# A change to a kernel

A Trainium2 kernel in Tile for eight cores. Each change is traced through the code before it is run; then its result is given, and at the end why.

## The inputs

From the reference program:

~~~python
kernel_name = 'mk_adaln_d1_jaxref_r8_ba7110'
~~~

The reference program's inputs, by name, type and shape, before any split over the cores:

~~~text
L0_attn_x: bfloat16 [1, 2048, 128]
L0_attn_w_qkv: bfloat16 [128, 16, 192]
L0_attn_w_out: bfloat16 [16, 64, 128]
L0_ffn_Wr: bfloat16 [8, 128]
L0_ffn_br: bfloat16 [8]
L0_ffn_W1: bfloat16 [8, 512, 128]
L0_ffn_b1: bfloat16 [8, 512]
L0_ffn_W2: bfloat16 [8, 128, 512]
L0_ffn_b2: bfloat16 [8, 128]
L0_c: bfloat16 [1, 128]
L0_wmod: bfloat16 [128, 768]
~~~

## The kernel

This version passes the check below. Lines that stand in the diff are not repeated here, as marked.

~~~python
# ... lines 1 to 3 stand in the diff
F32 = mybir.dt.float32
# ... lines 5 to 16 stand in the diff
        "L0_ffn_W2": (SHARD8, None, None),
    }
def kernel(tc, ins, outs):
    nc = tc.nc
    x = ins["L0_attn_x"]
    wqkv = ins["L0_attn_w_qkv"]
    wout = ins["L0_attn_w_out"]
    Wr, br = ins["L0_ffn_Wr"], ins["L0_ffn_br"]
# ... lines 25 to 31 stand in the diff
        tc.sbuf_pool(name="probs", bufs=4) as pp,
# ... lines 33 to 57 stand in the diff
        nc.sync.dma_start(out=w1n[:], in_=W1[0].rearrange("(c p) d -> p c d", p=128))
        w2n = cp.tile([128, 512], BF, name="w2n")
        nc.sync.dma_start(out=w2n[:], in_=W2[0])
        wo = cp.tile([128, 8, 128], BF, name="wo")
        nc.sync.dma_start(out=wo[:], in_=wout.rearrange("(r h) d e -> (h d) r e", h=2))
        b1n = cp.tile([32, 128], BF, name="b1n")
        nc.sync.dma_start(out=b1n[:], in_=b1.rearrange("e (c p) -> (e c) p", p=128))
        wrn = cp.tile([8, 128], BF, name="wrn")
        nc.sync.dma_start(out=wrn[:], in_=Wr[:, :])
        brn = cp.tile([1, 8], BF, name="brn")
# ... lines 68 to 315 stand in the diff
~~~

## The check

Each version is built for the chip and then run in the instruction-level simulator with its race detector on. The run must end, and the outputs must be finite and agree with the reference within bounds. A version can fail by a data race, a semaphore race, a deadlock, NaN or inf, wrong values, a read of memory that it has not written, or a refusal by the build. The simulator fills memory that was never written with NaN and refuses most reads of bytes that still belong to an earlier tile. Tile gives a tile its slot at its first write; tiles of one tag take their slots in the order in which the code first writes them, while other ready work may be reordered; a deadlock over slots is found when the kernel is built.

## Change 1, to the kernel above

~~~diff
--- before.py
+++ after.py
@@ -1,3 +1,4 @@
+from collections import deque
 import concourse.bass as bass
 import concourse.tile as tile
 from concourse import mybir
@@ -5,12 +6,16 @@
 BF = mybir.dt.bfloat16
 ALU = mybir.AluOpType
 ACT = mybir.ActivationFunctionType
+AX = mybir.AxisListType
+ET = mybir.EngineType
 GROUPS = [list(range(8))]
 SHARD8 = ("core_a", "core_b", "hbm")
 T = 2048
 CH = 512
 NCH = T // CH
 EPS = 1e-5
+QCHUNKS = [(0, 512), (512, 512), (1024, 512), (1536, 512)]
+PIECES = [(0, 1024), (1024, 1024)]
 def input_shard_spec():
     return {
         "L0_ffn_W1": (SHARD8, None, None),
@@ -25,7 +30,7 @@
     W1, b1, W2, b2 = ins["L0_ffn_W1"], ins["L0_ffn_b1"], ins["L0_ffn_W2"], ins["L0_ffn_b2"]
     c_in, wmod = ins["L0_c"], ins["L0_wmod"]
     out = outs[0]
-    PIECES = [(0, 1024), (1024, 1024)]
+    NP = len(PIECES)
     with (
         tc.sbuf_pool(name="const", bufs=1) as cp,
         tc.sbuf_pool(name="work", bufs=2) as wp,
@@ -33,25 +38,22 @@
         tc.psum_pool(name="psS", bufs=2) as psS,
         tc.psum_pool(name="psO", bufs=1) as psO,
         tc.psum_pool(name="psM", bufs=2) as psM,
+        tc.manual_schedule(engines={ET.PE, ET.DVE, ET.Activation, ET.Pool, ET.SP}),
     ):
+        nc.scalar.preload_act_table_set("natural_log_exp_and_others")
         wall = cp.tile([128, 8, 1024], BF, name="wall")
         orecv = [cp.tile([128, 8, n // 8], BF, name=f"orecv{i}") for i, (_, n) in enumerate(PIECES)]
         yrecv = [cp.tile([n // 8, 8, 128], BF, name=f"yrecv{i}") for i, (_, n) in enumerate(PIECES)]
-        pid_sp = nc.sync.partition_id()
-        xs = []
-        for c in range(NCH):
-            t = cp.tile([128, 4, 128], BF, name=f"xs{c}")
-            xs.append(t)
+        xs = [cp.tile([128, 4, 128], BF, name=f"xs{c}") for c in range(NCH)]
         xv = x[0].rearrange("(c p t) e -> c p t e", c=NCH, p=128)
+        cT = cp.tile([128, 1], BF, name="cT")
+        wm = cp.tile([128, 768], BF, name="wm")
+        wqn = cp.tile([128, 2, 3, 64], BF, name="wqn")
         nc.sync.dma_start(out=xs[0][:], in_=xv[0])
-        cT = cp.tile([128, 1], BF, name="cT")
         nc.scalar.dma_start(out=cT[:], in_=c_in.rearrange("o p -> p o"))
-        wm = cp.tile([128, 768], BF, name="wm")
-        nc.scalar.dma_start(out=wm[:], in_=wmod[:, :])
-        wqn = cp.tile([128, 2, 3, 64], BF, name="wqn")
-        nc.sync.dma_start(out=wqn[:].rearrange("e h s d -> e h (s d)"), in_=wqkv[:, bass.ds(pid_sp * 2, 2), :])
-        wq = cp.tile([128, 3, 2, 64], BF, name="wq")
-        nc.vector.tensor_copy(wq[:].rearrange("e s h d -> e h s d"), wqn[:])
+        nc.sync.dma_start(out=wm[:], in_=wmod[:, :])
+        pid_act = nc.scalar.partition_id()
+        nc.scalar.dma_start(out=wqn[:].rearrange("e h s d -> e h (s d)"), in_=wqkv[:, bass.ds(pid_act * 2, 2), :])
         for c in range(1, NCH):
             nc.sync.dma_start(out=xs[c][:], in_=xv[c])
         w1n = cp.tile([128, 4, 128], BF, name="w1n")
@@ -68,248 +70,411 @@
         nc.sync.dma_start(out=brn[:], in_=br[:].unsqueeze(0))
         b2n = cp.tile([1, 8, 128], BF, name="b2n")
         nc.sync.dma_start(out=b2n[:], in_=b2[:, :].unsqueeze(0))
+        pid_sp = nc.sync.partition_id()
         xown = []
         for i, (t0, n) in enumerate(PIECES):
             t = cp.tile([n // 8, 128], BF, name=f"xown{i}")
             nc.sync.dma_start(out=t[:], in_=x[0, bass.ds(pid_sp * (n // 8) + t0, n // 8), :])
             xown.append(t)
+        epsc = cp.tile([128, 1], F32, name="epsc")
+        nc.vector.memset(epsc[:], EPS)
+        mhalf = cp.tile([128, 4], F32, name="mhalf")
+        nc.vector.memset(mhalf[:], -0.5)
         identf = cp.tile([128, 128], F32, name="identf")
         nc.gpsimd.memset(identf[:], 1.0)
         nc.gpsimd.affine_select(out=identf[:], in_=identf[:], compare_op=ALU.is_equal, fill=0.0,
                                 base=0, pattern=[[1, 128]], channel_multiplier=-1)
         ident = cp.tile([128, 128], BF, name="ident")
-        nc.vector.tensor_copy(ident[:], identf[:])
+        nc.gpsimd.tensor_copy(ident[:], identf[:])
+        v = cp.tile([128, 16, 2, 65], BF, name="v")
+        nc.gpsimd.memset(v[:, :, :, 64:65], 1.0)
         onesf = cp.tile([128, 128], F32, name="onesf")
-        nc.vector.memset(onesf[:], 1.0)
+        nc.gpsimd.memset(onesf[:], 1.0)
         onerow = cp.tile([128, 128], BF, name="onerow")
-        nc.vector.memset(onerow[:], 0.0)
-        nc.vector.memset(onerow[0:1, :], 1.0)
-        epsc = cp.tile([128, 1], F32, name="epsc")
-        nc.vector.memset(epsc[:], EPS)
+        nc.gpsimd.memset(onerow[:], 0.0)
+        nc.gpsimd.memset(onerow[0:1, :], 1.0)
         desc8 = cp.tile([128, 8], F32, name="desc8")
         for e in range(8):
-            nc.vector.memset(desc8[:, e:e + 1], float(8 - e))
-        sg = cp.tile([128, 1], F32, name="sg")
-        nc.scalar.activation(sg[:], cT[:], ACT.Exp, scale=-1.0)
-        nc.vector.tensor_scalar_add(sg[:], sg[:], 1.0)
-        nc.vector.reciprocal(sg[:], sg[:])
-        sil = cp.tile([128, 1], F32, name="sil")
-        nc.vector.tensor_mul(sil[:], sg[:], cT[:])
-        sil2 = cp.tile([128, 2], BF, name="sil2")
-        nc.vector.tensor_copy(sil2[:, 0:1], sil[:])
-        nc.vector.tensor_sub(sil2[:, 1:2], sil[:], sil2[:, 0:1])
-        psm = psM.tile([128, 6, 2], F32, name="psmod", tag="m")
-        for j in range(6):
-            nc.tensor.matmul(psm[:, j, :], lhsT=wm[:, j * 128:(j + 1) * 128], rhs=sil2[:], start=True, stop=True)
-        mod2 = cp.tile([128, 6, 2], F32, name="mod2")
-        nc.vector.tensor_copy(mod2[:], psm[:])
+            nc.gpsimd.memset(desc8[:, e:e + 1], float(8 - e))
+        b2g = cp.tile([128, 8, 128], BF, name="b2g")
+        nc.gpsimd.memset(b2g[:], 0.0)
+        wq = cp.tile([128, 3, 2, 64], BF, name="wq")
         mod = cp.tile([128, 6], F32, name="mod")
-        nc.vector.tensor_add(mod[:], mod2[:, :, 0], mod2[:, :, 1])
         sc1 = cp.tile([128, 2], F32, name="sc1")
-        nc.vector.tensor_scalar_add(sc1[:], mod[:, 1::3], 1.0)
         gate = cp.tile([128, 2], F32, name="gate")
-        gmag = cp.tile([128, 2], F32, name="gmag")
-        gsgn = cp.tile([128, 2], F32, name="gsgn")
-        nc.vector.scalar_tensor_tensor(out=gmag[:], in0=mod[:, 2::3], scalar=-1.0, in1=mod[:, 2::3], op0=ALU.mult, op1=ALU.max)
-        nc.vector.tensor_scalar_max(gmag[:], gmag[:], 0.25)
-        nc.vector.tensor_scalar(gsgn[:], mod[:, 2::3], 0.0, 2.0, op0=ALU.is_ge, op1=ALU.mult)
-        nc.vector.scalar_tensor_tensor(out=gate[:], in0=gsgn[:], scalar=-1.0, in1=gmag[:], op0=ALU.add, op1=ALU.mult)
+        def modulation():
+            sg = cp.tile([128, 1], F32, name="sg")
+            nc.scalar.activation(sg[:], cT[:], ACT.Exp, scale=-1.0)
+            nc.vector.tensor_scalar_add(sg[:], sg[:], 1.0)
+            nc.vector.reciprocal(sg[:], sg[:])
+            sil = cp.tile([128, 1], F32, name="sil")
+            nc.vector.tensor_mul(sil[:], sg[:], cT[:])
+            sil2 = cp.tile([128, 2], BF, name="sil2")
+            nc.vector.tensor_copy(sil2[:, 0:1], sil[:])
+            nc.vector.tensor_sub(sil2[:, 1:2], sil[:], sil2[:, 0:1])
+            psm = psM.tile([128, 6, 2], F32, name="psmod", tag="m")
+            for j in range(6):
+                nc.tensor.matmul(psm[:, j, :], lhsT=wm[:, j * 128:(j + 1) * 128], rhs=sil2[:], start=True, stop=True)
+            yield
+            mod2 = cp.tile([128, 6, 2], F32, name="mod2")
+            nc.vector.tensor_copy(mod2[:], psm[:])
+            nc.vector.tensor_add(mod[:], mod2[:, :, 0], mod2[:, :, 1])
+            nc.vector.tensor_scalar_add(sc1[:], mod[:, 1::3], 1.0)
+            yield
+            gmag = cp.tile([128, 2], F32, name="gmag")
+            gsgn = cp.tile([128, 2], F32, name="gsgn")
+            nc.vector.scalar_tensor_tensor(out=gmag[:], in0=mod[:, 2::3], scalar=-1.0, in1=mod[:, 2::3],
+                                           op0=ALU.mult, op1=ALU.max)
+            nc.vector.tensor_scalar_max(gmag[:], gmag[:], 0.25)
+            nc.vector.tensor_scalar(gsgn[:], mod[:, 2::3], 0.0, 2.0, op0=ALU.is_ge, op1=ALU.mult)
+            nc.vector.scalar_tensor_tensor(out=gate[:], in0=gsgn[:], scalar=-1.0, in1=gmag[:],
+                                           op0=ALU.add, op1=ALU.mult)
         qT = cp.tile([128, T], BF, name="qT")
         kT = cp.tile([128, T], BF, name="kT")
-        v = cp.tile([128, 16, 2, 65], BF, name="v")
-        nc.vector.memset(v[:, :, :, 64:65], 1.0)
-        def ln_chunk(c):
+        ln = {}
+        def ln_stats(c, on_act):
             st = wp.tile([128, 4, 6], F32, name="st", tag="st")
             mv = wp.tile([128, 4, 2], F32, name="mv", tag="mv")
+            rs = wp.tile([128, 4], F32, name="rs", tag="rs")
             for t in range(4):
                 nc.vector.bn_stats(st[:, t, :], xs[c][:, t, :])
             for t in range(4):
                 nc.vector.bn_aggr(mv[:, t, :], st[:, t, :])
-            rs = wp.tile([128, 4], F32, name="rs", tag="rs")
-            nc.scalar.activation(rs[:], mv[:, :, 1], ACT.Ln, bias=epsc[:])
-            nc.scalar.activation(rs[:], rs[:], ACT.Exp, scale=-0.5)
+            if on_act:
+                nc.scalar.activation(rs[:], mv[:, :, 1], ACT.Ln, bias=epsc[:])
+                nc.scalar.activation(rs[:], rs[:], ACT.Exp, scale=-0.5)
+            else:
+                vr = wp.tile([128, 4], F32, name="vr", tag="vr")
+                nc.vector.tensor_scalar_add(vr[:], mv[:, :, 1], EPS)
+                nc.gpsimd.tensor_tensor(out=rs[:], in0=vr[:], in1=mhalf[:], op=ALU.pow)
+            ln[c] = (mv, rs)
+        def evac(eng, o, i):
+            if eng == "a":
+                nc.scalar.copy(o, i)
+            else:
+                nc.vector.tensor_copy(o, i)
+        def qkv(c, early, engs="vvvv"):
+            mv, rs = ln[c]
             xn = wp.tile([128, 4, 128], BF, name="xn", tag="xn")
+            if early:
+                nm = wp.tile([128, 4], F32, name="nm", tag="nm")
+                nc.vector.scalar_tensor_tensor(out=nm[:], in0=mv[:, :, 0], scalar=-1.0, in1=rs[:], op0=ALU.mult, op1=ALU.mult)
             for t in range(4):
-                nc.vector.tensor_scalar(xn[:, t, :], xs[c][:, t, :], mv[:, t, 0:1], rs[:, t:t + 1],
-                                        op0=ALU.subtract, op1=ALU.mult)
+                if early and t >= 2:
+                    nc.scalar.activation(xn[:, t, :], xs[c][:, t, :], ACT.Identity, bias=nm[:, t:t + 1], scale=rs[:, t:t + 1])
+                else:
+                    nc.vector.tensor_scalar(xn[:, t, :], xs[c][:, t, :], mv[:, t, 0:1], rs[:, t:t + 1],
+                                            op0=ALU.subtract, op1=ALU.mult)
+            yield
             pst = psM.tile([128, 4, 128], BF, name="pst", tag="m")
             for t in range(4):
                 nc.tensor.transpose(pst[:, t, :], xn[:, t, :], ident[:])
+            yield
             hT = wp.tile([128, 512], BF, name="hT", tag="hT")
-            nc.vector.tensor_scalar(hT[:].rearrange("e (p t) -> e t p", t=4), pst[:], sc1[:, 0:1], mod[:, 0:1],
-                                    op0=ALU.mult, op1=ALU.add)
+            ho = hT[:].rearrange("e (p t) -> e t p", t=4)
+            if engs[0] == "a":
+                nc.scalar.activation(ho, pst[:], ACT.Identity, bias=mod[:, 0:1], scale=sc1[:, 0:1])
+            else:
+                nc.vector.tensor_scalar(ho, pst[:], sc1[:, 0:1], mod[:, 0:1], op0=ALU.mult, op1=ALU.add)
+            yield
             cs = slice(c * CH, (c + 1) * CH)
-            for off, dst in ((0, qT), (1, kT)):
+            for w, dst in ((1, kT), (0, qT)):
                 ps = psM.tile([128, 512], F32, name="psqk", tag="m")
-                nc.tensor.matmul(ps[:], lhsT=wq[:, off, :, :].rearrange("e h d -> e (h d)"), rhs=hT[:], start=True, stop=True)
-                nc.vector.tensor_copy(dst[:, cs], ps[:])
+                nc.tensor.matmul(ps[:], lhsT=wq[:, w, :, :].rearrange("e h d -> e (h d)"), rhs=hT[:], start=True, stop=True)
+                evac(engs[1 + w], dst[:, cs], ps[:])
+                yield
             psv = psM.tile([128, 4, 2, 64], F32, name="psv", tag="m")
             for t in range(4):
-                nc.tensor.matmul(psv[:, t, :, :].rearrange("p h d -> p (h d)"), lhsT=hT[:, t * 128:(t + 1) * 128], rhs=wq[:, 2, :, :].rearrange("e h d -> e (h d)"),
-                                 start=True, stop=True)
-            nc.vector.tensor_copy(v[:, c * 4:(c + 1) * 4, :, 0:64], psv[:])
-        rinv = cp.tile([128, 16, 2], F32, name="rinv")
-        oT = cp.tile([128, T], BF, name="oT")
-        def attn_chunk(c):
-            acc = [psO.tile([128, 4, 65], F32, name=f"acc{h}", tag=f"acc{h}") for h in range(2)]
-            units = [[(j, 0, 0, 512)] for j in range(4 * c)]
-            units += [[(4 * c, 0, 0, 512)], [(4 * c + 1, 0, 1, 384)],
-                      [(4 * c + 2, 0, 2, 256), (4 * c + 3, 256, 3, 128)]]
-            first = [True, True]
-            for u in units:
-                s = psS.tile([128, 2, 512], F32, name="s", tag="S")
-                p = pp.tile([128, 2, 512], BF, name="p", tag="p")
-                wtot = sum(w for *_, w in u)
-                for (j, so, t0, w) in u:
-                    for h in range(2):
-                        hs = slice(h * 64, h * 64 + 64)
-                        q0 = c * CH + t0 * 128
-                        nc.tensor.matmul(s[:, h, so:so + w], lhsT=kT[hs, j * 128:(j + 1) * 128],
-                                         rhs=qT[hs, q0:q0 + w], start=True, stop=True)
-                nc.scalar.activation(p[:, :, 0:wtot], s[:, :, 0:wtot], ACT.Exp, scale=0.125)
-                for (j, so, t0, w) in u:
-                    if j >= 4 * c:
-                        nc.gpsimd.affine_select(out=p[:, :, so:so + 128], in_=p[:, :, so:so + 128],
-                                                compare_op=ALU.is_ge, fill=0.0, base=0,
-                                                pattern=[[0, 2], [1, 128]], channel_multiplier=-1)
-                for (j, so, t0, w) in u:
-                    for t in range(t0, 4):
-                        for h in range(2):
-                            o = so + (t - t0) * 128
-                            nc.tensor.matmul(acc[h][:, t, :], lhsT=p[:, h, o:o + 128], rhs=v[:, j, h, :],
-                                             start=first[h], stop=(j == 4 * c + 3), skip_group_check=True)
-                            first[h] = False
-            on = wp.tile([128, 4, 2, 64], BF, name="on", tag="on")
-            for h in range(2):
-                ri = rinv[:, c * 4:(c + 1) * 4, h]
-                nc.vector.reciprocal(ri, acc[h][:, :, 64])
-                nc.vector.tensor_tensor(out=on[:, :, h, :], in0=acc[h][:, :, 0:64],
-                                        in1=ri.unsqueeze(2).to_broadcast([128, 4, 64]), op=ALU.mult)
-            pst = psM.tile([128, 4, 128], BF, name="psto", tag="m")
-            for t in range(4):
-                nc.tensor.transpose(pst[:, t, :], on[:, t, :, :].rearrange("p h d -> p (h d)"), ident[:])
-            nc.vector.tensor_copy(oT[:, c * CH:(c + 1) * CH], pst[:].rearrange("p t q -> p (t q)"))
-        with tc.collective(replica_groups=GROUPS,
-                           shared_outs=[wall[:]] + [t[:] for t in orecv] + [t[:] for t in yrecv],
-                           sems=1 + 2 * len(PIECES)) as cc:
-            ln_chunk(0)
-            wown = cp.tile([128, 1024], BF, name="wown")
-            w2g = cp.tile([128, 512], BF, name="w2g")
+                nc.tensor.matmul(psv[:, t, :, :].rearrange("p h d -> p (h d)"), lhsT=hT[:, t * 128:(t + 1) * 128],
+                                 rhs=wq[:, 2, :, :].rearrange("e h d -> e (h d)"), start=True, stop=True)
+            yield
+            evac(engs[3], v[:, c * 4:(c + 1) * 4, :, 0:64], psv[:])
+        def ln_qkv(c):
+            ln_stats(c, False)
+            yield
+            yield
+            yield from qkv(c, False)
+        wown = cp.tile([128, 1024], BF, name="wown")
+        w2g = cp.tile([128, 512], BF, name="w2g")
+        b1T = cp.tile([128, 32], F32, name="b1T")
+        wrT = cp.tile([128, 8], F32, name="wrT")
+        wog = cp.tile([128, 8, 128], BF, name="wog")
+        brB = cp.tile([128, 8], F32, name="brB")
+        gB = [cp.tile([128, 128], F32, name=f"gB{g}") for g in range(2)]
+        def weights(cc):
             nc.gpsimd.tensor_scalar_mul(w2g[:], w2n[:], gate[:, 1:2])
             psw = psM.tile([128, 4, 128], BF, name="psw1", tag="m")
             for k in range(4):
                 nc.tensor.transpose(psw[:, k, :], w1n[:, k, :], ident[:])
+            yield
             nc.vector.tensor_copy(wown[:, 0:512], psw[:].rearrange("p a b -> p (a b)"))
+            yield
             psw = psM.tile([128, 4, 128], BF, name="psw2", tag="m")
             for k in range(4):
                 nc.tensor.transpose(psw[:, k, :], w2g[:, k * 128:(k + 1) * 128], ident[:])
+            yield
             nc.vector.tensor_copy(wown[:, 512:1024], psw[:].rearrange("p a b -> p (a b)"))
+            yield
             inc = cc.remote_dma_broadcast_einops(wall[:], wown[:], remote_sem=cc.sems[0], repeat="R p f -> S p R f")
             cc.wait_inc(cc.sems[0], inc, acquire=[wall[:]])
+            yield
+        def tables():
+            dgs = []
+            for g in range(2):
+                dg = wp.tile([128, 128], F32, name="dg", tag="dg")
+                nc.vector.tensor_scalar_mul(dg[:], identf[:], gate[:, g:g + 1])
+                dgs.append(dg)
+            yield
+            for g in range(2):
+                psg = psM.tile([128, 128], F32, name="psg", tag="m")
+                nc.tensor.matmul(psg[:], lhsT=onesf[:], rhs=dgs[g][:], start=True, stop=True)
+                yield
+                nc.vector.tensor_copy(gB[g][:], psg[:])
+                yield
+            nc.gpsimd.tensor_tensor(out=wog[:], in0=wo[:], in1=gB[0][:].unsqueeze(1).to_broadcast([128, 8, 128]),
+                                    op=ALU.mult)
             psb = psM.tile([128, 64], BF, name="psb", tag="m")
             nc.tensor.transpose(psb[:, 0:32], b1n[:], ident[0:32, 0:32])
-            b1T = cp.tile([128, 32], F32, name="b1T")
+            yield
             nc.vector.tensor_copy(b1T[:], psb[:, 0:32])
             psb = psM.tile([128, 64], BF, name="psb2", tag="m")
             nc.tensor.transpose(psb[:, 0:8], wrn[:], ident[0:8, 0:8])
-            wrT = cp.tile([128, 8], F32, name="wrT")
+            yield
             nc.vector.tensor_copy(wrT[:], psb[:, 0:8])
-            gB = []
-            for g in range(2):
-                dg = wp.tile([128, 128], F32, name="dg", tag="dg")
-                nc.vector.tensor_scalar_mul(dg[:], identf[:], gate[:, g:g + 1])
-                psg = psM.tile([128, 128], F32, name="psg", tag="m")
-                nc.tensor.matmul(psg[:], lhsT=onesf[:], rhs=dg[:], start=True, stop=True)
-                t = cp.tile([128, 128], F32, name=f"gB{g}")
-                nc.vector.tensor_copy(t[:], psg[:])
-                gB.append(t)
-            wog = cp.tile([128, 8, 128], BF, name="wog")
-            nc.gpsimd.tensor_tensor(out=wog[:], in0=wo[:], in1=gB[0][:].unsqueeze(1).to_broadcast([128, 8, 128]),
-                                    op=ALU.mult)
-            b2g = cp.tile([128, 8, 128], BF, name="b2g")
-            nc.gpsimd.memset(b2g[:], 0.0)
+            brf = cp.tile([1, 8], F32, name="brf")
+            nc.vector.tensor_copy(brf[:], brn[:])
             nc.vector.tensor_tensor(out=b2g[0:1, :, :], in0=b2n[:],
                                     in1=gB[1][0:1, :].unsqueeze(1).to_broadcast([1, 8, 128]), op=ALU.mult)
-            brf = cp.tile([1, 8], F32, name="brf")
-            nc.vector.tensor_copy(brf[:], brn[:])
+            yield
             psr = psM.tile([128, 8], F32, name="psbr", tag="m")
             nc.tensor.matmul(psr[:], lhsT=onesf[0:1, :], rhs=brf[:], start=True, stop=True)
-            brB = cp.tile([128, 8], F32, name="brB")
+            yield
             nc.vector.tensor_copy(brB[:], psr[:])
-            def piece(i, tail):
-                t0, n = PIECES[i]
-                m = n // 8
-                inc = cc.remote_dma_broadcast_einops(
-                    orecv[i][:], oT[:, t0:t0 + n].rearrange("p (s f) -> p s f", s=8),
-                    remote_sem=cc.sems[1 + 2 * i], rearrange="R p S f -> S p R f")
-                cc.wait_inc(cc.sems[1 + 2 * i], inc, acquire=[orecv[i][:]])
-                psx = psM.tile([128, 128], F32, name="psx", tag="m")
-                for r in range(8):
-                    nc.tensor.matmul(psx[0:m, :], lhsT=orecv[i][:, r, :], rhs=wog[:, r, :], start=(r == 0), stop=(r == 7))
-                x2 = wp.tile([128, 128], F32, name="x2", tag="x2")
-                nc.vector.tensor_add(x2[0:m, :], psx[0:m, :], xown[i][:])
-                st = wp.tile([128, 6], F32, name="st2", tag="st2")
-                mv = wp.tile([128, 2], F32, name="mv2", tag="mv2")
-                rs = wp.tile([128, 1], F32, name="rs2", tag="rs2")
-                nc.vector.bn_stats(st[0:m, :], x2[0:m, :])
-                nc.vector.bn_aggr(mv[0:m, :], st[0:m, :])
+        rinv = cp.tile([128, 16, 2], F32, name="rinv")
+        oT = cp.tile([128, T], BF, name="oT")
+        def chunk_units(q0, n):
+            kd = q0 // 128
+            segs = [(kd + i, i, n - 128 * i) for i in range(n // 128)] + [(j, 0, n) for j in range(kd)]
+            units = []
+            while segs:
+                u, used = [], 0
+                for sg in list(segs):
+                    if used + sg[2] <= 512:
+                        u.append((sg[0], used, sg[1], sg[2]))
+                        used += sg[2]
+                        segs.remove(sg)
+                units.append((u, used))
+            return units
+        steps = []
+        for ci, (q0, n) in enumerate(QCHUNKS):
+            us = chunk_units(q0, n)
+            for ui, (u, used) in enumerate(us):
+                steps.append((ci, u, used, ui == 0, ui == len(us) - 1))
+        S, P, ACC = {}, {}, {}
+        def qk(i):
+            ci, u, used, _, _ = steps[i]
+            s = psS.tile([128, 2, 512], F32, name="s", tag="S")
+            for (j, so, t0, w) in u:
+                for h in range(2):
+                    hs = slice(h * 64, h * 64 + 64)
+                    q0 = QCHUNKS[ci][0] + t0 * 128
+                    nc.tensor.matmul(s[:, h, so:so + w], lhsT=kT[hs, j * 128:(j + 1) * 128],
+                                     rhs=qT[hs, q0:q0 + w], start=True, stop=True)
+            S[i] = s
+        def ex(i):
+            ci, u, used, _, _ = steps[i]
+            p = pp.tile([128, 2, 512], BF, name="p", tag="p")
+            nc.scalar.activation(p[:, :, 0:used], S[i][:, :, 0:used], ACT.Exp, scale=0.125)
+            for (j, so, t0, w) in u:
+                if j >= QCHUNKS[ci][0] // 128:
+                    nc.gpsimd.affine_select(out=p[:, :, so:so + 128], in_=p[:, :, so:so + 128],
+                                            compare_op=ALU.is_ge, fill=0.0, base=0,
+                                            pattern=[[0, 2], [1, 128]], channel_multiplier=-1)
+            P[i] = p
+        def pv(i):
+            ci, u, used, fst, lst = steps[i]
+            nt = QCHUNKS[ci][1] // 128
+            if fst:
+                ACC[ci] = [psO.tile([128, 4, 65], F32, name=f"acc{h}", tag=f"acc{h}") for h in range(2)]
+            acc = ACC[ci]
+            mms = [(j, so + (t - t0) * 128, t, h) for (j, so, t0, w) in u for t in range(t0, nt) for h in range(2)]
+            for k, (j, o, t, h) in enumerate(mms):
+                nc.tensor.matmul(acc[h][:, t, :], lhsT=P[i][:, h, o:o + 128], rhs=v[:, j, h, :],
+                                 start=fst and k < 2, stop=lst and k >= len(mms) - 2, skip_group_check=True)
+        def normalise(ci):
+            q0, n = QCHUNKS[ci]
+            nt, k0 = n // 128, q0 // 128
+            on = wp.tile([128, 4, 2, 64], BF, name="on", tag="on")
+            for h in range(2):
+                ri = rinv[:, k0:k0 + nt, h]
+                nc.vector.reciprocal(ri, ACC[ci][h][:, 0:nt, 64])
+                nc.vector.tensor_tensor(out=on[:, 0:nt, h, :], in0=ACC[ci][h][:, 0:nt, 0:64],
+                                        in1=ri.unsqueeze(2).to_broadcast([128, nt, 64]), op=ALU.mult)
+            return on
+        def out_T(ci, on):
+            q0, n = QCHUNKS[ci]
+            nt = n // 128
+            pst = psM.tile([128, 4, 128], BF, name="psto", tag="m")
+            for t in range(nt):
+                nc.tensor.transpose(pst[:, t, :], on[:, t, :, :].rearrange("p h d -> p (h d)"), ident[:])
+            yield
+            nc.vector.tensor_copy(oT[:, q0:q0 + n], pst[:, 0:nt, :].rearrange("p t q -> p (t q)"))
+            yield
+        def piece(cc, i, tail):
+            t0, n = PIECES[i]
+            m = n // 8
+            inc = cc.remote_dma_broadcast_einops(
+                orecv[i][:], oT[:, t0:t0 + n].rearrange("p (s f) -> p s f", s=8),
+                remote_sem=cc.sems[1 + 2 * i], rearrange="R p S f -> S p R f")
+            cc.wait_inc(cc.sems[1 + 2 * i], inc, acquire=[orecv[i][:]])
+            yield
+            yield
+            psx = psM.tile([128, 128], F32, name="psx", tag="m")
+            for r in range(8):
+                nc.tensor.matmul(psx[0:m, :], lhsT=orecv[i][:, r, :], rhs=wog[:, r, :], start=(r == 0), stop=(r == 7))
+                if r == 3:
+                    yield
+            yield
+            x2 = wp.tile([128, 128], F32, name="x2", tag="x2")
+            nc.vector.tensor_add(x2[0:m, :], psx[0:m, :], xown[i][:])
+            st = wp.tile([128, 6], F32, name="st2", tag="st2")
+            mv = wp.tile([128, 2], F32, name="mv2", tag="mv2")
+            rs = wp.tile([128, 1], F32, name="rs2", tag="rs2")
+            nc.vector.bn_stats(st[0:m, :], x2[0:m, :])
+            nc.vector.bn_aggr(mv[0:m, :], st[0:m, :])
+            if tail:
                 nc.scalar.activation(rs[0:m, :], mv[0:m, 1:2], ACT.Ln, bias=epsc[0:m, :])
                 nc.scalar.activation(rs[0:m, :], rs[0:m, :], ACT.Exp, scale=-0.5)
-                xn = wp.tile([128, 128], F32, name="xn2", tag="xn2")
-                nc.vector.tensor_scalar(xn[0:m, :], x2[0:m, :], mv[0:m, 0:1], rs[0:m, 0:1], op0=ALU.subtract, op1=ALU.mult)
-                pst = psM.tile([128, 128], F32, name="pst2", tag="m")
-                nc.tensor.transpose(pst[:, 0:m], xn[0:m, :], identf[0:m, 0:m])
-                h2 = wp.tile([128, 128], BF, name="h2", tag="h2")
-                nc.vector.tensor_scalar(h2[:, 0:m], pst[:, 0:m], sc1[:, 1:2], mod[:, 3:4], op0=ALU.mult, op1=ALU.add)
-                h2f = wp.tile([128, 128], F32, name="h2f", tag="h2f")
-                nc.vector.tensor_scalar(h2f[:, 0:m], pst[:, 0:m], sc1[:, 1:2], mod[:, 3:4], op0=ALU.mult, op1=ALU.add)
-                psl = psM.tile([128, 8], F32, name="psl", tag="m")
-                nc.tensor.matmul(psl[0:m, :], lhsT=h2f[:, 0:m], rhs=wrT[:], start=True, stop=True)
-                lg = wp.tile([128, 8], F32, name="lg", tag="lg")
-                nc.vector.tensor_add(lg[0:m, :], psl[0:m, :], brB[0:m, :])
-                mx = wp.tile([128, 2], F32, name="mx", tag="mx")
-                nc.vector.reduce_max(mx[0:m, 0:1], lg[0:m, :], axis=mybir.AxisListType.X)
-                sc = wp.tile([128, 8], F32, name="sc", tag="sc")
-                nc.vector.scalar_tensor_tensor(out=sc[0:m, :], in0=lg[0:m, :], scalar=mx[0:m, 0:1], in1=desc8[0:m, :],
-                                               op0=ALU.is_ge, op1=ALU.mult)
-                nc.vector.reduce_max(mx[0:m, 1:2], sc[0:m, :], axis=mybir.AxisListType.X)
-                oh = wp.tile([128, 8], F32, name="oh", tag="oh")
-                nc.vector.tensor_scalar(oh[0:m, :], sc[0:m, :], mx[0:m, 1:2], None, op0=ALU.is_equal)
-                prev = x2
-                for e in range(8):
-                    psz = psM.tile([128, 4, 128], F32, name="psz", tag="m")
-                    for k in range(4):
-                        nc.tensor.matmul(psz[:, k, 0:m], lhsT=wall[:, e, k * 128:(k + 1) * 128], rhs=h2[:, 0:m],
-                                         start=True, stop=True)
-                    hz = wp.tile([128, 4, 128], BF, name="hz", tag="hz")
-                    for k in range(4):
-                        bb = b1T[:, e * 4 + k:e * 4 + k + 1]
-                        if tail and k % 2:
-                            nc.scalar.activation(hz[:, k, 0:m], psz[:, k, 0:m], ACT.Relu, bias=bb)
-                        else:
-                            nc.vector.tensor_scalar(hz[:, k, 0:m], psz[:, k, 0:m], bb, 0.0, op0=ALU.add, op1=ALU.max)
-                    psy = psM.tile([128, 128], F32, name="psy", tag="m")
-                    for k in range(4):
-                        nc.tensor.matmul(psy[0:m, :], lhsT=hz[:, k, 0:m], rhs=wall[:, e, 512 + k * 128:512 + (k + 1) * 128],
-                                         start=(k == 0), stop=False)
-                    nc.tensor.matmul(psy[0:m, :], lhsT=onerow[:, 0:m], rhs=b2g[:, e, :], start=False, stop=True)
-                    if e < 7:
-                        ya = wp.tile([128, 128], F32, name="ya", tag="ya")
+            else:
+                vr = wp.tile([128, 1], F32, name="vr2", tag="vr2")
+                nc.vector.tensor_scalar_add(vr[0:m, :], mv[0:m, 1:2], EPS)
+                nc.gpsimd.tensor_tensor(out=rs[0:m, :], in0=vr[0:m, :], in1=mhalf[0:m, 0:1], op=ALU.pow)
+            yield
+            xn = wp.tile([128, 128], F32, name="xn2", tag="xn2")
+            nc.vector.tensor_scalar(xn[0:m, :], x2[0:m, :], mv[0:m, 0:1], rs[0:m, 0:1], op0=ALU.subtract, op1=ALU.mult)
+            yield
+            pst = psM.tile([128, 128], F32, name="pst2", tag="m")
+            nc.tensor.transpose(pst[:, 0:m], xn[0:m, :], identf[0:m, 0:m])
+            yield
+            h2 = wp.tile([128, 128], BF, name="h2", tag="h2")
+            nc.vector.tensor_scalar(h2[:, 0:m], pst[:, 0:m], sc1[:, 1:2], mod[:, 3:4], op0=ALU.mult, op1=ALU.add)
+            h2f = wp.tile([128, 128], F32, name="h2f", tag="h2f")
+            nc.vector.tensor_scalar(h2f[:, 0:m], pst[:, 0:m], sc1[:, 1:2], mod[:, 3:4], op0=ALU.mult, op1=ALU.add)
+            yield
+            def zmm(e):
+                if tail:
+                    zt = psS.tile([128, 2, 512], F32, name="ztail", tag="S")[:, 0, :].rearrange("p (k t) -> p k t", k=4)
+                else:
+                    zt = psM.tile([128, 4, 128], F32, name="psz", tag="m")
+                for k in range(4):
+                    nc.tensor.matmul(zt[:, k, 0:m], lhsT=wall[:, e, k * 128:(k + 1) * 128], rhs=h2[:, 0:m],
+                                     start=True, stop=True)
+                return zt
+            def relu(e, zt):
+                hz = wp.tile([128, 4, 128], BF, name="hz", tag="hz")
+                for k in range(4):
+                    bb = b1T[:, e * 4 + k:e * 4 + k + 1]
+                    if tail and k >= 2:
+                        nc.scalar.activation(hz[:, k, 0:m], zt[:, k, 0:m], ACT.Relu, bias=bb)
                     else:
-                        ya = wp.tile([128, 128], BF, name="yo", tag="yo")
-                    nc.vector.scalar_tensor_tensor(out=ya[0:m, :], in0=psy[0:m, :], scalar=oh[0:m, e:e + 1], in1=prev[0:m, :],
-                                                   op0=ALU.mult, op1=ALU.add)
-                    prev = ya
-                inc = cc.remote_dma_broadcast_einops(yrecv[i][:], prev[0:m, :], remote_sem=cc.sems[2 + 2 * i],
-                                                     repeat="R p e -> S p R e")
-                cc.wait_inc(cc.sems[2 + 2 * i], inc, acquire=[yrecv[i][:]])
-                nc.sync.dma_start(out=out[0, t0:t0 + n, :].rearrange("(r p) e -> p r e", r=8), in_=yrecv[i][:])
-            attn_chunk(0)
-            ln_chunk(1)
-            attn_chunk(1)
-            ln_chunk(2)
-            ln_chunk(3)
-            attn_chunk(2)
-            piece(0, False)
-            attn_chunk(3)
-            piece(1, True)
+                        nc.vector.tensor_scalar(hz[:, k, 0:m], zt[:, k, 0:m], bb, 0.0, op0=ALU.add, op1=ALU.max)
+                return hz
+            psl = psM.tile([128, 8], F32, name="psl", tag="m")
+            nc.tensor.matmul(psl[0:m, :], lhsT=h2f[:, 0:m], rhs=wrT[:], start=True, stop=True)
+            zt = zmm(0)
+            yield
+            lg = wp.tile([128, 8], F32, name="lg", tag="lg")
+            nc.vector.tensor_add(lg[0:m, :], psl[0:m, :], brB[0:m, :])
+            hz = relu(0, zt)
+            zt = zmm(1)
+            yield
+            mx = wp.tile([128, 2], F32, name="mx", tag="mx")
+            nc.vector.reduce_max(mx[0:m, 0:1], lg[0:m, :], axis=AX.X)
+            sc = wp.tile([128, 8], F32, name="sc", tag="sc")
+            nc.vector.scalar_tensor_tensor(out=sc[0:m, :], in0=lg[0:m, :], scalar=mx[0:m, 0:1], in1=desc8[0:m, :],
+                                           op0=ALU.is_ge, op1=ALU.mult)
+            nc.vector.reduce_max(mx[0:m, 1:2], sc[0:m, :], axis=AX.X)
+            oh = wp.tile([128, 8], F32, name="oh", tag="oh")
+            nc.vector.tensor_scalar(oh[0:m, :], sc[0:m, :], mx[0:m, 1:2], None, op0=ALU.is_equal)
+            prev = x2
+            for e in range(8):
+                if e < 7:
+                    hzn = relu(e + 1, zt)
+                    yield
+                psy = psM.tile([128, 128], F32, name="psy", tag="m")
+                for k in range(4):
+                    nc.tensor.matmul(psy[0:m, :], lhsT=hz[:, k, 0:m], rhs=wall[:, e, 512 + k * 128:512 + (k + 1) * 128],
+                                     start=(k == 0), stop=False)
+                nc.tensor.matmul(psy[0:m, :], lhsT=onerow[:, 0:m], rhs=b2g[:, e, :], start=False, stop=True)
+                if e < 6:
+                    zt = zmm(e + 2)
+                ya = wp.tile([128, 128], F32 if e < 7 else BF, name="ya", tag="ya" if e < 7 else "yo")
+                yield
+                nc.vector.scalar_tensor_tensor(out=ya[0:m, :], in0=psy[0:m, :], scalar=oh[0:m, e:e + 1], in1=prev[0:m, :],
+                                               op0=ALU.mult, op1=ALU.add)
+                prev = ya
+                hz = hzn
+            inc = cc.remote_dma_broadcast_einops(yrecv[i][:], prev[0:m, :], remote_sem=cc.sems[2 + 2 * i],
+                                                 repeat="R p e -> S p R e")
+            cc.wait_inc(cc.sems[2 + 2 * i], inc, acquire=[yrecv[i][:]])
+            nc.sync.dma_start(out=out[0, t0:t0 + n, :].rearrange("(r p) e -> p r e", r=8), in_=yrecv[i][:])
+        def run(g):
+            for _ in g:
+                pass
+        with tc.collective(replica_groups=GROUPS,
+                           shared_outs=[wall[:]] + [t[:] for t in orecv] + [t[:] for t in yrecv],
+                           sems=1 + 2 * NP) as cc:
+            mg = modulation()
+            ln_stats(0, True)
+            next(mg)
+            g0 = qkv(0, True, "vava")
+            next(g0)
+            nc.vector.tensor_copy(wq[:].rearrange("e s h d -> e h s d"), wqn[:])
+            next(g0)
+            next(mg)
+            run(g0)
+            ln_stats(1, True)
+            g1 = qkv(1, True, "avav")
+            side = [g1, mg]
+            g2, g3 = ln_qkv(2), ln_qkv(3)
+            queue = deque([g2, tables(), weights(cc), g3])
+            WIDTH = 2
+            ready = {1: g1, 2: g2, 3: g3}
+            def advance():
+                while len(side) < WIDTH and queue:
+                    side.append(queue.popleft())
+                for g in list(side):
+                    try:
+                        next(g)
+                    except StopIteration:
+                        side.remove(g)
+            N = len(steps)
+            done_tokens = 0
+            pi = 0
+            qk(0)
+            for i in range(N):
+                ex(i)
+                if i + 1 < N:
+                    if steps[i + 1][3]:
+                        need = QCHUNKS[steps[i + 1][0]][0] // CH
+                        gen = ready.get(need)
+                        while gen in side or gen in queue:
+                            advance()
+                    qk(i + 1)
+                if i >= 1:
+                    pv(i - 1)
+                    if steps[i - 1][4]:
+                        ci = steps[i - 1][0]
+                        on = normalise(ci)
+                        queue.appendleft(out_T(ci, on))
+                        done_tokens += QCHUNKS[ci][1]
+                        if pi < NP and sum(PIECES[pi]) == done_tokens:
+                            queue.insert(1, piece(cc, pi, False))
+                            pi += 1
+                advance()
+            pv(N - 1)
+            on = normalise(steps[N - 1][0])
+            queue.append(out_T(steps[N - 1][0], on))
+            while side or queue:
+                advance()
+            run(piece(cc, NP - 1, True))
~~~

### Trace

1. The diff, in order.
 - Imports, `AX`, `ET`, `QCHUNKS` (four of 512) and module-level `PIECES`, with the same values.
 - `tc.manual_schedule(...)` for five engines, and an activation table preload.
 - Input DMAs reordered; `wqn` now goes through ACT, and the `wq` copy moves later.
 - Constants move to Pool; `mhalf` is new.
 - `modulation`, `ln_stats`, `qkv`, `weights`, `tables`, `out_T` and `piece` become generators; psM tag `m` keeps 2 slots.
 - Attention becomes 36 steps `qk`/`ex`/`pv` on tags `S` (2), `p` (4) and `acc0/1` (1).
 - The tail piece puts its `zt` into tag `S`.
 - A driver with `side`, `queue` and `WIDTH = 2` interleaves the generators.

2. PSUM space. `s` is 2×512 fp32, 4 KiB, so two slots take 4 banks. acc0 and acc1 (4×65×4 = 1040 B) take one bank each, and psM takes two. The sum is 8, exactly the banks there are. `ztail` has the shape of `s`, and `[:, 0, :]` is one 2 KiB bank.

3. Attention units. For n = 512, `segs` starts (kd,0,512), (kd+1,1,384), (kd+2,2,256), (kd+3,3,128), then kd full blocks. Greedy packing gives [512], [384+128], [256], then one unit per full block. The counts are 3, 7, 11 and 15, so steps 0–2, 3–9, 10–20 and 21–35. In [384+128] the second segment has so = 384, t0 = 3, and `p[:, :, 384:512]` is its masked diagonal. Every score matmul stays within one 512-column half.

4. Are the accumulators started correctly? `start=fst and k < 2` marks t=0,h=0 and t=0,h=1, one per acc bank. The first unit spans t = 0..3, so t = 1..3 meet cleared bits and overwrite. The Trainium skill's PSUM page says a matmul without the start flag overwrites where the bit is clear and adds where it is set. Later units add onto all of these. This holds.

5. Slots in the attention loop. `qk(i+1)` needs the slot of S[i-1], whose reader `ex(i-1)` was emitted a trip earlier. `acc` for the next chunk is first written in the `pv` after `normalise` was emitted. `p` has 4 slots and at most two live units. No cycle here.

6. Prologue. `ln_stats(0)`, then `next(mg)` writes `psm`; `next(g0)` writes `xn`; `wq` is copied; `next(g0)` writes `pst`. Two `m` tiles are live. `next(mg)` reads `psm` and writes `mod`, `sc1`; then `run(g0)` reads `pst`. Later `kT`, `qT` and `psv` tiles are each evacuated before another is needed. With "vava", w=1 picks index 2 (v), w=0 index 1 (a), and v picks index 3 (a). All are PSUM reads by DVE or ACT.

7. Does the driver ever emit a read before its write? Count `next` calls to exhaustion: g1 7, mg 1 more, g2 and g3 9, tables 10, weights 6, out_T 3.
 - i=0: g1(1); mg ends and `gate` is written. i=1: g1(2), g2(1).
 - i=2: chunk 1 needs g1: five advances bring g1 to 7 (ends) and g2 to 6; then g2(7), tables(1).
 - i=3: out_T(0) goes to the front; g2(8), tables(2). i=4: g2 ends, tables(3). i=5..7: tables(4..6), out_T(0) ends.
 - i=8, 9: tables(7,8), weights(1,2). At i=9 chunk 2 needs g2, which is finished.
 `gate` precedes both tables and weights, and each chunk's q, k and v precede their use.

8. The suspicious spot is `queue.insert(1, piece(cc, pi, False))`. If out_T(1) and the piece entered `side` in the same advance, out_T would emit only transposes before the piece broadcasts `oT[:, 0:1024]`, whose second half would be unwritten. Does it occur? At i=10, `done_tokens` is 1024 = sum((0,1024)), and the queue is out_T(1), piece, g3; side is full: tables(9), weights(3). i=11: tables ends, weights(4). i=12: out_T(1) takes the only free place; weights(5), out_T(1) step 1. i=13: weights ends, out_T(1) step 2 copies into `oT`. i=14: the piece enters behind it and only then broadcasts. `wall`, `wog`, `b1T`, `wrT`, `brB` and `b2g` are all emitted by then. The danger is real in form but these counts miss it.

9. psM slots beside the piece. i=15: piece(2), g3(1). i=16: `psx` opens, closed by `x2` at i=18 before g3 opens `pst`; i=19: g3 reads it. At i=20 chunk 3 needs g3, so: piece `pst2` with g3's k; piece reads `pst2`, g3's q; then piece opens `psl` and `zt`, and g3 opens `psv`, a third tile. Is it a deadlock? PE stands at `psv`; the next DVE work is `lg`, reading `psl`, then `relu(0)`, reading `zt`, neither needing PE beyond that point. `psl` frees, `psv` proceeds, `zmm(1)` takes the slot of `zt`, and g3 evacuates `psv`. No cycle.

10. out_T(2) enters beside the piece at i≥21. If `psy` and `zmm(e+2)` are live when `psto` is opened, the next DVE work reads `psy`. If `psto` is opened first, `zmm` waits on `psto`, whose copy is emitted in the same advance without DVE work on that `zmm` ahead of it. Both resolve. out_T(3) is queued only after the loop, when the piece has ended, and runs alone.

11. Expert pipeline. Entering e=0: hz=relu(0), zt=zmm(1). Trip 0: hzn=relu(1), psy(0), zt=zmm(2). Trip 3: relu(4) on zmm(4), psy(3), zmm(5). Trip 6: relu(7) on zmm(7), no new zmm. Trip 7: hz is relu(7). hz(e+1) reuses the slot of hz(e-1), whose matmuls were emitted the trip before. `ya` needs two slots and has two.

12. The last piece. The condition for pi=1 would need 2048 tokens inside the loop, but the last `pv` is outside, so it is not emitted twice. The queue drains, out_T(3) writes columns 1536–2047, then `run(piece(cc, NP - 1, True))` uses sems 3 and 4 of five. Tail `zt` reads split between DVE and ACT lie in one bank; the framework orders same-bank engine pairs.

13. New operands. Pool's `pow` takes SBUF fp32 `vr` and `mhalf`, both written; no Pool operand is in PSUM. (var+eps)^-0.5 equals the former Ln/Exp. `nm` = -mean·rs makes the Identity form match. The Trainium skill does not say whether Pool accepts `pow`. SBUF growth is a few small tiles.

14. Collectives: each send precedes its wait in emission, the order is the same on all cores, and each has its own semaphore. Fixed engine order adds stalls but no cycle found.

15. Forecast: a pass. The riskiest access is the piece's broadcast of `oT`, closed by `nc.vector.tensor_copy(oT[:, q0:q0 + n], ...)` emitted one advance earlier. What remains uncertain is builder acceptance of the fixed schedule and of `pow`.

Verdict before the run: it passes the check (chance of passing: 80 in 100).

### Result

The version passed the check.

## Why change 1 passed

A near version read memory that it had not written, or went out of bounds:

~~~text
concourse.bass_interp.WorkerFailure: Worker process crashed during simulation: 1 (exit code 1), 2 (exit code 1), 3 (exit code 1), 4 (exit code 1), 5 (exit code 1), 6 (exit code 1), 7 (exit code 1), 8 (exit code 1)
Worker 1 raised RuntimeError: Attempt to read data for sbuf tensor kT_188 (id: 41) accessed memory that's uninitialized
(The other workers' errors are in this exception's `raised`, and on stderr.)
~~~

From that version to this one:

~~~diff
--- before.py
+++ after.py
@@ -437,6 +437,8 @@
             g1 = qkv(1, True, "avav")
             side = [g1, mg]
-            queue = deque([ln_qkv(2), tables(), weights(cc), ln_qkv(3)])
+            g2, g3 = ln_qkv(2), ln_qkv(3)
+            queue = deque([g2, tables(), weights(cc), g3])
             WIDTH = 2
+            ready = {1: g1, 2: g2, 3: g3}
             def advance():
                 while len(side) < WIDTH and queue:
@@ -456,6 +458,6 @@
                     if steps[i + 1][3]:
                         need = QCHUNKS[steps[i + 1][0]][0] // CH
-                        gen = {1: g1}.get(need)
-                        while gen is not None and gen in side:
+                        gen = ready.get(need)
+                        while gen in side or gen in queue:
                             advance()
                     qk(i + 1)
~~~

The place that could most easily break is a chunk's first `qk`, which reads `kT` and `qT` columns that a side generator must have written in earlier emitted lines. By the code, the third and fourth chunks' columns come from `g2` and `g3`, which advance only through the driver.

`gen = ready.get(need)` with `while gen in side or gen in queue:` runs the matching generator to its end before `qk(i + 1)`. Counting calls, `g2` ends at i=4, well before its gate at i=9. `g3` enters only at i=15, behind the piece, and has had five of its nine calls when i=20 is reached. Its `kT` copy is in the sixth call and its `qT` copy in the seventh. The gate gives it four more advances, so both copies precede `qk(21)`.

In the near version `{1: g1}.get(need)` returned None for need 3, so `qk(21)` was emitted with `kT` columns from 1536 on unwritten. The message, "sbuf tensor kT_188 ... uninitialized", fits that; it names neither chunk nor instruction, but by the counts `qk(21)` is the only `qk` emitted before the `kT` copy it needs, since `g3`'s sixth call then comes in the `advance()` that ends i=20. The rule comes from the order of emission in the code, and the uninitialised read from the message. The same near gate still covered `g1`.

The trace in hindsight. One detail of step 1 is false: `ln_stats` holds no `yield` and is a plain function called directly, while the generator `ln_qkv` is missing from that list. The counts and the conclusion do not rest on it, and the other steps hold on recount. Steps 7 and 9 decided it: `g2` is finished by i=4, and at i=20 chunk 3 "needs g3", after which four advances complete it. Step 9 used that gate without quoting it or asking what would happen without it, and step 15 named the `oT` broadcast as the riskiest access, whereas the near run failed on `kT`. The result settles in the simulator the open doubts of step 13 about Pool `pow` and of step 15 about the fixed schedule: the build accepted both. It does not settle either on a chip (not run).

To carry over. When work moves into generators that a driver interleaves, count the calls each has received before every step that reads its buffers, and check that the gate covers each producer, whether it is running or still queued.
